# A change to a kernel

A Trainium2 kernel in Tile. Each change is traced through the code before it is run; then its result is given, and at the end why.

## The inputs

From the reference program:

~~~python
kernel_name = 'mk_hybrid_d2_jaxref_r8_948e2f'
~~~

The reference program's inputs, by name, type and shape:

~~~text
L0_attn_a_x: float32 [2, 1024, 128]
L0_attn_a_query_proj: float32 [16, 64, 128]
L0_attn_a_key_proj: float32 [128, 64]
L0_attn_a_value_proj: float32 [128, 64]
L0_attn_a_output_proj: float32 [128, 16, 64]
L0_attn_b_w_q: float32 [16, 64, 128]
L0_attn_b_w_k: float32 [16, 64, 128]
L0_attn_b_w_v: float32 [16, 64, 128]
L0_attn_b_w_o: float32 [128, 1024]
L0_ffn_weight: float32 [128, 128]
L0_ffn_bias: float32 [128]
L1_attn_a_Wq: float32 [128, 16, 64]
L1_attn_a_Wkv_down: float32 [128, 32]
L1_attn_a_Wk_up: float32 [32, 16, 64]
L1_attn_a_Wv_up: float32 [32, 16, 64]
L1_attn_a_Wout: float32 [16, 64, 128]
L1_attn_b_Q_w: float32 [16, 128, 64]
L1_attn_b_Q_b: float32 [16, 64]
L1_attn_b_K_w: float32 [16, 128, 64]
L1_attn_b_K_b: float32 [16, 64]
L1_attn_b_V_w: float32 [16, 128, 64]
L1_attn_b_V_b: float32 [16, 64]
L1_attn_b_O_w: float32 [16, 64, 128]
L1_attn_b_O_b: float32 [128]
L1_ffn_router: float32 [128, 8]
L1_ffn_experts_gate: float32 [8, 128, 64]
L1_ffn_experts_up: float32 [8, 128, 64]
L1_ffn_experts_down: float32 [8, 64, 128]
L1_ffn_shared_gate: float32 [128, 128]
L1_ffn_shared_up: float32 [128, 128]
L1_ffn_shared_down: float32 [128, 128]
~~~

## The kernel

This version passes the check below. Lines that stand in the diff are not repeated here, as marked.

~~~python
from collections import deque
from contextlib import ExitStack
import concourse.bass as bass
import concourse.tile as tile
from concourse import mybir
from concourse.masks import make_identity
from concourse._compat import with_exitstack
F32 = mybir.dt.float32
BF16 = mybir.dt.bfloat16
I32 = mybir.dt.int32
AF = mybir.ActivationFunctionType
ALU = mybir.AluOpType
AX = mybir.AxisListType
PSUM = bass.MemoryType.PSUM
P = 128
B, S, D = 2, 1024, 128
NT = S // P
H, DH = 16, 64
NPAIR = H // 2
QB = 512
NQB = S // QB
TPB = QB // P
AB = 256
NAB = S // AB
TPA = AB // P
NE, DE = 8, 64
LD = 32
MXB = 32
NEG = -float(2.0**100)
SCALE = 1.0 / 8.0
LAG = 2
@with_exitstack
def kernel_body(ctx: ExitStack, tc: tile.TileContext, a: dict, out: bass.AP):
    nc = tc.nc
# ... lines 35 to 48 stand in the diff
    for b in range(B):
        xb = xpool.tile([P, NT, D], F32, tag=f"x{b}", name=f"x{b}")
        for g in range(NT // TPB):
            nc.sync.dma_start(
                out=xb[:, g * TPB : (g + 1) * TPB, :],
                in_=a["x"][b, g * QB : (g + 1) * QB, :].rearrange("(t p) d -> p t d", p=P),
            )
        x_sb.append(xb)
    def load_attn(names):
        w = {}
        for key, src in names.items():
            ap = a[src]
            if key == "wo":
                t = wpool.tile([P, NPAIR, D], F32, tag="wo", name=f"wo_{src}")
                nc.sync.dma_start(out=t, in_=ap.rearrange("(c p) d -> p c d", p=P))
            elif key == "wk2":
                t = wpool.tile([D, 2, DH], F32, tag=key, name=f"{key}_{src}")
                for h in range(2):
                    nc.sync.dma_start(out=t[:, h, :], in_=ap)
            else:
                t = wpool.tile(list(ap.shape), F32, tag=key, name=f"{key}_{src}")
                nc.sync.dma_start(out=t, in_=ap)
            w[key] = t
        return w
    w_names = [
        {"wk2": "l0a_wk", "wv1": "l0a_wv", "wq": "l0a_wq"},
        {"wq": "l0b_wq", "wk": "l0b_wk", "wv": "l0b_wv"},
        {"wq": "l1a_wq", "wk": "l1a_wk", "wv": "l1a_wv"},
        {"wq": "l1b_wq", "wk": "l1b_wk", "wv": "l1b_wv"},
    ]
    wo_names = ["l0a_wo", "l0b_wo", "l1a_wo", "l1b_wo"]
    weights = {0: load_attn(w_names[0])}
    wo = {0: load_attn({"wo": wo_names[0]})["wo"]}
    ident = const.tile([P, P], F32, tag="ident", name="ident")
    make_identity(nc, ident)
    unit_f = work.tile([P, 2, P], F32, tag="f512", name="unit_f", bufs=6)
    over_f = work.tile([P, 2, P], F32, tag="f512", name="over_f", bufs=6)
    nc.gpsimd.memset(unit_f, 0.0)
    nc.gpsimd.memset(over_f, 0.0)
    for r in (slice(0, DH), slice(DH, P)):
        for f in range(2):
            nc.gpsimd.affine_select(
                out=unit_f[r, f, :], in_=unit_f[r, f, :], pattern=[[-1, P]],
                compare_op=ALU.not_equal, fill=1.0, base=f * DH, channel_multiplier=1,
            )
            nc.gpsimd.affine_select(
                out=over_f[r, f, :], in_=over_f[r, f, :], pattern=[[-1, P]],
                compare_op=ALU.is_ge, fill=NEG, base=f * DH, channel_multiplier=1,
            )
    unit = const.tile([P, 2, P], BF16, tag="unit", name="unit")
    over = const.tile([P, 2, P], BF16, tag="over", name="over")
    nc.vector.tensor_copy(unit, unit_f)
    nc.vector.tensor_copy(over, over_f)
    sel = const.tile([NE, NE // 2, 2, DE], F32, tag="sel", name="sel")
    nc.gpsimd.memset(sel, 1.0)
    nc.gpsimd.affine_select(
        out=sel, in_=sel, pattern=[[-2, NE // 2], [-1, 2], [0, DE]], compare_op=ALU.is_equal,
        fill=0.0, base=0, channel_multiplier=1,
    )
    lower = const.tile([P, NE, NE], F32, tag="lower", name="lower")
    nc.gpsimd.memset(lower, 1.0)
    nc.gpsimd.affine_select(
        out=lower, in_=lower, pattern=[[1, NE], [-1, NE]], compare_op=ALU.is_gt,
        fill=0.0, base=0, channel_multiplier=0,
    )
    def load_const(name, shape, src, eng=nc.gpsimd):
        t = const.tile(shape, F32, tag=name, name=name)
        eng.dma_start(out=t, in_=src)
        return t
    ffn_w = load_const("ffn_w", [P, D], a["ffn_w"])
    ffn_bias = load_const("ffn_bias", [P, D], a["ffn_b"].partition_broadcast(P))
# ... lines 120 to 126 stand in the diff
    m_up = load_const("m_up", [D, NE * DE], a["m_up"])
    m_down = load_const("m_down", [P, NE // 2, D], a["m_down"].rearrange("(c p) d -> p c d", p=P))
    m_sgate = load_const("m_sgate", [D, P], a["m_sgate"])
    m_sup = load_const("m_sup", [D, P], a["m_sup"])
    m_sdown = load_const("m_sdown", [P, D], a["m_sdown"])
    def layernorm(xt, nm):
        st = small.tile([P, TPB, nc.vector.BN_STATS_DIM], F32, tag="bst", name=f"bst_{nm}")
        mv = small.tile([P, TPB, 2], F32, tag="bmv", name=f"bmv_{nm}")
        for t in range(TPB):
            nc.vector.bn_stats(out=st[:, t, :], in_=xt[:, t, :])
            nc.vector.bn_aggr(out=mv[:, t, :], in_=st[:, t, :])
        va = small.tile([P, TPB], F32, tag="lnva", name=f"lnva_{nm}")
        y = small.tile([P, TPB], F32, tag="lny", name=f"lny_{nm}")
        t2 = small.tile([P, TPB], F32, tag="lnt", name=f"lnt_{nm}")
        nc.vector.tensor_scalar(out=va, in0=mv[:, :, 1], scalar1=1e-5, scalar2=None, op0=ALU.add)
        nc.vector.tensor_scalar(
            out=t2.bitcast(I32), in0=va.bitcast(I32), scalar1=1, scalar2=None,
            op0=ALU.arith_shift_right,
        )
        nc.vector.tensor_scalar(
            out=y.bitcast(I32), in0=t2.bitcast(I32), scalar1=-1.0, scalar2=float(0x5F3759DF),
            op0=ALU.mult, op1=ALU.add,
        )
        for _ in range(3):
            nc.gpsimd.tensor_tensor(out=t2, in0=y, in1=y, op=ALU.mult)
            nc.gpsimd.tensor_tensor(out=t2, in0=t2, in1=va, op=ALU.mult)
            nc.gpsimd.tensor_scalar(
# ... lines 154 to 166 stand in the diff
            nc.tensor.transpose(pt[:, t * P : (t + 1) * P], xn[:, t, :], ident)
        nc.scalar.copy(xT, pt)
    def group(b, g):
        return x_sb[b][:, g * TPB : (g + 1) * TPB, :]
    def mx_round(src, n, nm):
        nb = n // MXB
        blk = src.rearrange("p (c k) -> p c k", k=MXB)
        sc = small.tile([P, QB // MXB], F32, tag="mxs", name=f"mxs_{nm}")
        rs = small.tile([P, QB // MXB], F32, tag="mxr", name=f"mxr_{nm}")
        nc.vector.tensor_reduce(
            out=sc[:, :nb], in_=blk, axis=AX.X, op=ALU.max, apply_absolute_value=True
        )
        nc.vector.tensor_scalar(
            out=sc[:, :nb], in0=sc[:, :nb], scalar1=1.0 / 7.5, scalar2=1e-30,
            op0=ALU.mult, op1=ALU.max,
        )
        nc.vector.reciprocal(out=rs[:, :nb], in_=sc[:, :nb])
        def tmp(k):
            return work.tile([P, QB], F32, tag="f512", name=f"mx{k}_{nm}", bufs=6)[:, :n]
        y, m, t, r = tmp("y"), tmp("m"), tmp("t"), tmp("r")
        nc.vector.tensor_tensor(
            out=y.rearrange("p (c k) -> p c k", k=MXB), in0=blk,
            in1=rs[:, :nb].unsqueeze(2).to_broadcast([P, nb, MXB]), op=ALU.mult,
        )
        nc.vector.tensor_scalar(
# ... lines 192 to 199 stand in the diff
        yield None
        nc.vector.tensor_tensor(out=t, in0=r, in1=y, op=ALU.subtract)
        nc.vector.scalar_tensor_tensor(out=t, in0=t, scalar=16.0, in1=m, op0=ALU.mult, op1=ALU.is_ge)
        yield None
        nc.vector.scalar_tensor_tensor(out=t, in0=t, scalar=0.125, in1=m, op0=ALU.mult, op1=ALU.mult)
        nc.vector.tensor_tensor(out=r, in0=r, in1=t, op=ALU.subtract)
        nc.vector.tensor_tensor(
            out=y.rearrange("p (c k) -> p c k", k=MXB), in0=r.rearrange("p (c k) -> p c k", k=MXB),
            in1=sc[:, :nb].unsqueeze(2).to_broadcast([P, nb, MXB]), op=ALU.mult,
        )
        yield y
    ffn_wT = const.tile([P, D], F32, tag="ffn_wT", name="ffn_wT")
    def quantize_weight():
        for wd in mx_round(ffn_w, D, "w"):
            if wd is None:
                yield
        pw = ps_m.tile([P, QB], F32, tag="pm", name="pw")
        nc.tensor.transpose(pw[:, :D], wd, ident)
        nc.scalar.copy(ffn_wT, pw[:, :D])
        yield
# ... lines 220 to 233 stand in the diff
                po[:, t, :], lhsT=xT[:, t * P : (t + 1) * P], rhs=ffn_wT, start=True, stop=True
            )
        o = work.tile([P, TPB, D], F32, tag="t512", name=f"fo_{k}")
        nc.vector.tensor_tensor(
# ... lines 238 to 252 stand in the diff
                pr[:, t, :], lhsT=xT[:, t * P : (t + 1) * P], rhs=m_router, start=True, stop=True
            )
        mx = small.tile([P, TPB], F32, tag="rmx", name=f"rmx_{k}")
        nc.vector.tensor_reduce(out=mx, in_=pr, axis=AX.X, op=ALU.max)
        pb = small.tile([P, TPB, NE], F32, tag="rpb", name=f"rpb_{k}")
        nc.vector.tensor_tensor(
# ... lines 259 to 271 stand in the diff
        eq = work.tile([P, TPB, NE, NE], F32, tag="req", name=f"req_{k}", bufs=1)
        nc.vector.tensor_tensor(out=gt, in0=pj, in1=pe, op=ALU.is_gt)
        nc.vector.tensor_tensor(out=eq, in0=pj, in1=pe, op=ALU.is_equal)
# ... lines 275 to 281 stand in the diff
        coef = small.tile([P, TPB, NE], F32, tag="rcf", name=f"rcf_{k}")
        nc.vector.scalar_tensor_tensor(
            out=coef, in0=rank, scalar=1.5, in1=pb, op0=ALU.is_lt, op1=ALU.mult
        )
# ... lines 286 to 294 stand in the diff
            wu = m_up[:, c * P : (c + 1) * P] if c < NE // 2 else m_sup
            gg = ps_m.tile([P, QB], F32, tag="pm", name=f"gg_{k}_{c}")
            nc.tensor.matmul(gg, lhsT=wg, rhs=xT, start=True, stop=True)
            sg = work.tile([P, QB], F32, tag="t512", name=f"sg_{k}_{c}")
            nc.scalar.activation(sg, gg, AF.Tanh, scale=0.5)
# ... lines 300 to 306 stand in the diff
            nc.vector.scalar_tensor_tensor(
                out=hc, in0=sg, scalar=0.5, in1=uu, op0=ALU.mult, op1=ALU.mult
            )
            hid.append(hc)
            if c < NE // 2:
                cb = ps_m.tile([P, QB], F32, tag="pm", name=f"cb_{k}_{c}")
                nc.tensor.matmul(
                    cb, lhsT=sel[:, c].rearrange("e h d -> e (h d)"), rhs=coefT,
# ... lines 315 to 321 stand in the diff
                nc.tensor.matmul(
                    po[:, t, :], lhsT=hid[c][:, t * P : (t + 1) * P],
                    rhs=m_down[:, c, :] if c < NE // 2 else m_sdown,
# ... lines 325 to 337 stand in the diff
        dict(nm="c", causal=True, kind="latent", ffn=moe_group, fnm="m"),
        dict(nm="d", causal=True, kind="bias", ffn=moe_group, fnm="n"),
    ]
    xTs, kvs, attnT, qT, kT, vs = {}, {}, {}, {}, {}, {}
# ... lines 342 to 351 stand in the diff
        if L["kind"] == "latent":
            lT = work.tile([LD, S], F32, tag="latT", name=f"latT_{k}", bufs=2)
            for hf in range(NQB):
                pl = ps_m.tile([LD, QB], F32, tag="pm", name=f"pl_{k}_{hf}")
                cols = slice(hf * QB, (hf + 1) * QB)
                nc.tensor.matmul(pl, lhsT=wkvd, rhs=xT[:, cols], start=True, stop=True)
                nc.scalar.copy(lT[:, cols], pl)
                yield
            kvs[li, b] = lT
        if L["kind"] == "shared":
            kk = qkp.tile([P, S], F32, tag="k", name=f"k_{k}")
            for hf in range(NQB):
                pk = ps_m.tile([P, QB], F32, tag="pm", name=f"pk_{k}_{hf}")
                cols = slice(hf * QB, (hf + 1) * QB)
                nc.tensor.matmul(
                    pk, lhsT=w["wk2"].rearrange("p h d -> p (h d)"), rhs=xT[:, cols],
                    start=True, stop=True,
                )
                nc.scalar.copy(kk[:, cols], pk)
                yield
            v = qkp.tile([P, NT, 2, DH], F32, tag="v", name=f"v_{k}")
            pv = ps_m.tile([P, NT, DH], F32, tag="pm", name=f"pv_{k}")
            for t in range(NT):
                nc.tensor.matmul(
                    pv[:, t, :], lhsT=xT[:, t * P : (t + 1) * P], rhs=w["wv1"],
                    start=True, stop=True,
                )
            nc.scalar.copy(v[:, :, 0, :], pv)
            nc.vector.tensor_copy(v[:, :, 1, :], pv)
            yield
            for p in range(NPAIR):
                kT[li, b, p], vs[li, b, p] = kk, v
    def project(u):
        li, b, p = u
        L, w = layers[li], weights[li]
        k = f"{L['nm']}{b * NPAIR + p}"
        hd = slice(p * P, (p + 1) * P)
        q = qT[u] = qkp.tile([P, S], F32, tag="q", name=f"q_{k}")
        for hf in range(NQB):
            cols = slice(hf * QB, (hf + 1) * QB)
            pp = ps_m.tile([P, QB], F32, tag="pm", name=f"pq_{k}_{hf}")
            nc.tensor.matmul(
                pp, lhsT=w["wq"][:, hd], rhs=xTs[li, b][:, cols], start=True, stop=True
            )
            if L["kind"] == "bias":
                nc.vector.tensor_scalar(
                    out=q[:, cols], in0=pp, scalar1=b_q[:, p : p + 1], scalar2=SCALE,
                    op0=ALU.add, op1=ALU.mult,
                )
            else:
                nc.vector.tensor_scalar(
                    out=q[:, cols], in0=pp, scalar1=SCALE, scalar2=None, op0=ALU.mult
                )
            yield
        if L["kind"] == "shared":
            return
        kk = kT[u] = qkp.tile([P, S], F32, tag="k", name=f"k_{k}")
        for hf in range(NQB):
            cols = slice(hf * QB, (hf + 1) * QB)
            pp = ps_m.tile([P, QB], F32, tag="pm", name=f"pk_{k}_{hf}")
            nc.tensor.matmul(
                pp, lhsT=w["wk"][:, hd], rhs=kvs[li, b][:, cols], start=True, stop=True
            )
            if L["kind"] == "bias":
                nc.scalar.activation(kk[:, cols], pp, AF.Identity, bias=b_k[:, p : p + 1])
            else:
                nc.scalar.copy(kk[:, cols], pp)
            yield
        v = vs[u] = qkp.tile([P, NT, 2, DH], F32, tag="v", name=f"v_{k}")
        for hf in range(NQB):
            pv = ps_m.tile([P, TPB, P], F32, tag="pm", name=f"pv_{k}_{hf}")
            for t in range(TPB):
                kt = hf * TPB + t
                nc.tensor.matmul(
                    pv[:, t, :], lhsT=kvs[li, b][:, kt * P : (kt + 1) * P], rhs=w["wv"][:, hd],
# ... lines 427 to 437 stand in the diff
            yield
# ... lines 439 to 576 stand in the diff
        for g in range(NQB):
            yield from finish_group(li, b, g)
        finished.add((li, b))
        if b == B - 1 and li < 3:
            wo[li + 1] = load_attn({"wo": wo_names[li + 1]})["wo"]
        for g in range(NQB):
            yield from L["ffn"](L["fnm"], b, g, li == 3)
        if li < 3:
            yield from start_batch(li + 1, b)
# ... lines 586 to 621 stand in the diff
                for part in parts:
                    drain(part)
                parts = []
                if n + 1 < len(units):
                    nu = units[n + 1]
                    if nu[:2] != u[:2]:
                        if nu[0] not in weights:
                            weights[nu[0]] = load_attn(w_names[nu[0]])
                        while nu[:2] not in xTs:
# ... lines 631 to 658 stand in the diff
        "x": i["L0_attn_a_x"],
        "l0a_wq": i["L0_attn_a_query_proj"].transpose(2, 0, 1).reshape(dm, H * DH),
        "l0a_wk": i["L0_attn_a_key_proj"],
        "l0a_wv": i["L0_attn_a_value_proj"],
        "l0a_wo": i["L0_attn_a_output_proj"].transpose(1, 2, 0).reshape(H * DH, dm),
        "l0b_wq": i["L0_attn_b_w_q"].transpose(2, 0, 1).reshape(dm, H * DH),
        "l0b_wk": i["L0_attn_b_w_k"].transpose(2, 0, 1).reshape(dm, H * DH),
        "l0b_wv": i["L0_attn_b_w_v"].transpose(2, 0, 1).reshape(dm, H * DH),
        "l0b_wo": i["L0_attn_b_w_o"].transpose(1, 0),
        "ffn_w": i["L0_ffn_weight"],
        "ffn_b": i["L0_ffn_bias"],
        "l1a_wq": i["L1_attn_a_Wq"].reshape(dm, H * DH),
        "l1a_wkvd": i["L1_attn_a_Wkv_down"],
        "l1a_wk": i["L1_attn_a_Wk_up"].reshape(LD, H * DH),
        "l1a_wv": i["L1_attn_a_Wv_up"].reshape(LD, H * DH),
        "l1a_wo": i["L1_attn_a_Wout"].reshape(H * DH, dm),
        "l1b_wq": i["L1_attn_b_Q_w"].transpose(1, 0, 2).reshape(dm, H * DH),
        "l1b_wk": i["L1_attn_b_K_w"].transpose(1, 0, 2).reshape(dm, H * DH),
        "l1b_wv": i["L1_attn_b_V_w"].transpose(1, 0, 2).reshape(dm, H * DH),
# ... lines 678 to 684 stand in the diff
        "m_up": i["L1_ffn_experts_up"].transpose(1, 0, 2).reshape(dm, NE * DE),
        "m_down": i["L1_ffn_experts_down"].reshape(NE * DE, dm),
        "m_sgate": i["L1_ffn_shared_gate"],
        "m_sup": i["L1_ffn_shared_up"],
        "m_sdown": i["L1_ffn_shared_down"],
    }
def kernel(**inputs):
    import numpy as _np
    import concourse.bacc as _bacc
    import concourse.tile as _tile
    from concourse import mybir as _mybir
    from concourse.bass_utils import run_bass_kernel_spmd as _run
    nc = _bacc.Bacc("TRN2", target_bir_lowering=False, num_devices=1)
    arrays, aps = {}, {}
    for name, v in _layouts({n: _np.asarray(v) for n, v in inputs.items()}).items():
        v = _np.ascontiguousarray(v)
        arrays[f"in_{name}"] = v
        aps[name] = nc.dram_tensor(
            f"in_{name}", v.shape, _mybir.dt.from_np(v.dtype), kind="ExternalInput"
        ).ap()
    out = nc.dram_tensor("out_0", (B, S, D), _mybir.dt.float32, kind="ExternalOutput").ap()
    with _tile.TileContext(nc) as tc:
        kernel_body(tc, aps, out)
    r = _run(nc, [arrays], core_ids=[0])
    return r.results[0]["out_0"]
~~~

## The check

Each version is built for the chip and then run in the instruction-level simulator with its race detector on. The run must end, and the outputs must be finite and agree with the reference within bounds. A version can fail by a data race, a semaphore race, a deadlock, NaN or inf, wrong values, a read of memory that it has not written, or a refusal by the build. The simulator fills memory that was never written with NaN and refuses most reads of bytes that still belong to an earlier tile. Tile gives a tile its slot at its first write; tiles of one tag take their slots in the order in which the code first writes them, while other ready work may be reordered; a deadlock over slots is found when the kernel is built.

## Change 1, to the kernel above

~~~diff
--- before.py
+++ after.py
@@ -35,14 +35,14 @@
     const = ctx.enter_context(tc.tile_pool(name="const", bufs=1))
     wpool = ctx.enter_context(tc.tile_pool(name="attn_w", bufs=1))
     xpool = ctx.enter_context(tc.tile_pool(name="x", bufs=1))
-    lnp = ctx.enter_context(tc.tile_pool(name="ln", bufs=2))
+    lnp = ctx.enter_context(tc.tile_pool(name="ln", bufs=1))
     work = ctx.enter_context(tc.tile_pool(name="work", bufs=2))
     small = ctx.enter_context(tc.tile_pool(name="small", bufs=4))
     qkp = ctx.enter_context(tc.tile_pool(name="qk", bufs=2))
     attp = ctx.enter_context(tc.tile_pool(name="att", bufs=1))
     probp = ctx.enter_context(tc.tile_pool(name="prob", bufs=LAG + 1))
-    probTp = ctx.enter_context(tc.tile_pool(name="probT", bufs=4))
-    ps_s = ctx.enter_context(tc.tile_pool(name="ps_s", bufs=2, space=PSUM))
+    probTp = ctx.enter_context(tc.tile_pool(name="probT", bufs=1))
+    ps_s = ctx.enter_context(tc.tile_pool(name="ps_s", bufs=1, space=PSUM))
     ps_av = ctx.enter_context(tc.tile_pool(name="ps_av", bufs=1, space=PSUM))
     ps_m = ctx.enter_context(tc.tile_pool(name="ps_m", bufs=3, space=PSUM))
     x_sb = []
@@ -120,7 +120,7 @@
     wkvd = load_const("wkvd", [D, LD], a["l1a_wkvd"])
     b_q = load_const("b_q", [P, NPAIR], a["l1b_bq"])
     b_k = load_const("b_k", [P, NPAIR], a["l1b_bk"])
-    b_v = load_const("b_v", [P, H * DH], a["l1b_bv"].partition_broadcast(P))
+    b_v = load_const("b_v", [P, NPAIR], a["l1b_bv"])
     b_o = load_const("b_o", [P, D], a["l1b_bo"].partition_broadcast(P))
     m_router = load_const("m_router", [D, NE], a["m_router"])
     m_gate = load_const("m_gate", [D, NE * DE], a["m_gate"])
@@ -154,13 +154,14 @@
                 out=t2, in0=t2, scalar1=-0.5, scalar2=1.5, op0=ALU.mult, op1=ALU.add
             )
             nc.gpsimd.tensor_tensor(out=y, in0=y, in1=t2, op=ALU.mult)
+        yield None
         xn = lnp.tile([P, TPB, D], F32, tag="xn", name=f"xn_{nm}")
         for t in range(TPB):
             nc.vector.tensor_scalar(
                 out=xn[:, t, :], in0=xt[:, t, :], scalar1=mv[:, t, 0:1], scalar2=y[:, t : t + 1],
                 op0=ALU.subtract, op1=ALU.mult,
             )
-        return xn
+        yield xn
     def transpose_into(xT, xn, nm):
         pt = ps_m.tile([P, QB], F32, tag="pm", name=f"pt_{nm}")
         for t in range(TPB):
@@ -192,8 +193,8 @@
             out=m.bitcast(I32), in0=y.bitcast(I32), scalar1=0x7F800000, scalar2=None,
             op0=ALU.bitwise_and,
         )
+        yield None
         nc.vector.tensor_scalar(out=m, in0=m, scalar1=1.0, scalar2=None, op0=ALU.max)
-        yield None
         big = 1.5 * 2.0**20
         nc.vector.scalar_tensor_tensor(out=t, in0=m, scalar=big, in1=y, op0=ALU.mult, op1=ALU.add)
         nc.vector.scalar_tensor_tensor(out=r, in0=m, scalar=-big, in1=t, op0=ALU.mult, op1=ALU.add)
@@ -220,14 +221,15 @@
     def dense_group(nm, b, g, last):
         k = f"{nm}{b}{g}"
         xt = group(b, g)
-        xn = layernorm(xt, k)
-        yield
+        for xn in layernorm(xt, k):
+            yield 0.7
         for xd in mx_round(xn.rearrange("p t d -> p (t d)"), QB, k):
             if xd is None:
-                yield
+                yield 0.7
+        yield 0.7
         xT = lnp.tile([P, QB], F32, tag="xTf", name=f"xT_{k}")
         transpose_into(xT, xd.rearrange("p (t d) -> p t d", d=D), k)
-        yield
+        yield 0.7
         po = ps_m.tile([P, TPB, D], F32, tag="pm", name=f"po_{k}")
         for t in range(TPB):
             nc.tensor.matmul(
@@ -238,15 +240,15 @@
             out=o, in0=po, in1=ffn_bias.unsqueeze(1).to_broadcast([P, TPB, D]), op=ALU.add
         )
         nc.gpsimd.tensor_tensor(out=xt, in0=xt, in1=o, op=ALU.add)
-        yield
+        yield 0.7
     def moe_group(nm, b, g, last):
         k = f"{nm}{b}{g}"
         xt = group(b, g)
         xT = lnp.tile([P, QB], F32, tag="xTf", name=f"xT_{k}")
-        xn = layernorm(xt, k)
-        yield
+        for xn in layernorm(xt, k):
+            yield 0.6
         transpose_into(xT, xn, k)
-        yield
+        yield 0.6
         pr = ps_m.tile([P, TPB, NE], F32, tag="pm", name=f"pr_{k}")
         for t in range(TPB):
             nc.tensor.matmul(
@@ -259,13 +261,14 @@
             out=pb, in0=pr, in1=mx.unsqueeze(2).to_broadcast([P, TPB, NE]), op=ALU.subtract
         )
         nc.scalar.activation(pb, pb, AF.Exp)
+        yield 0.6
         sm = small.tile([P, TPB], F32, tag="rsm", name=f"rsm_{k}")
         nc.vector.tensor_reduce(out=sm, in_=pb, axis=AX.X, op=ALU.add)
         nc.vector.reciprocal(out=sm, in_=sm)
         nc.vector.tensor_tensor(
             out=pb, in0=pb, in1=sm.unsqueeze(2).to_broadcast([P, TPB, NE]), op=ALU.mult
         )
-        yield
+        yield 0.6
         pe = pb.unsqueeze(3).to_broadcast([P, TPB, NE, NE])
         pj = pb.unsqueeze(2).to_broadcast([P, TPB, NE, NE])
         gt = work.tile([P, TPB, NE, NE], F32, tag="rgt", name=f"rgt_{k}", bufs=1)
@@ -275,7 +278,7 @@
         nc.vector.tensor_tensor(
             out=eq, in0=eq, in1=lower.unsqueeze(1).to_broadcast([P, TPB, NE, NE]), op=ALU.mult
         )
-        yield
+        yield 0.6
         nc.vector.tensor_tensor(out=gt, in0=gt, in1=eq, op=ALU.add)
         rank = small.tile([P, TPB, NE], F32, tag="rrk", name=f"rrk_{k}")
         nc.vector.tensor_reduce(out=rank, in_=gt, axis=AX.X, op=ALU.add)
@@ -286,9 +289,9 @@
         pc = ps_m.tile([NE, QB], F32, tag="pm", name=f"pc_{k}")
         for t in range(TPB):
             nc.tensor.transpose(pc[:, t * P : (t + 1) * P], coef[:, t, :], ident)
-        coefT = work.tile([NE, QB], F32, tag="cfT", name=f"cfT_{k}")
+        coefT = work.tile([NE, QB], F32, tag="cfT", name=f"cfT_{k}", bufs=1)
         nc.scalar.copy(coefT, pc)
-        yield
+        yield 0.6
         hid = []
         for c in range(NE // 2 + 1):
             wg = m_gate[:, c * P : (c + 1) * P] if c < NE // 2 else m_sgate
@@ -300,7 +303,7 @@
             nc.vector.scalar_tensor_tensor(
                 out=sg, in0=sg, scalar=1.0, in1=gg, op0=ALU.add, op1=ALU.mult
             )
-            yield
+            yield 0.6
             uu = ps_m.tile([P, QB], F32, tag="pm", name=f"uu_{k}_{c}")
             nc.tensor.matmul(uu, lhsT=wu, rhs=xT, start=True, stop=True)
             hc = work.tile([P, QB], F32, tag="f512", name=f"hid_{k}_{c}", bufs=6)
@@ -315,7 +318,7 @@
                     start=True, stop=True,
                 )
                 nc.vector.tensor_tensor(out=hc, in0=hc, in1=cb, op=ALU.mult)
-            yield
+            yield 0.6
         po = ps_m.tile([P, TPB, D], F32, tag="pm", name=f"po_{k}")
         for t in range(TPB):
             for c in range(NE // 2 + 1):
@@ -325,13 +328,13 @@
                     start=(c == 0), stop=(c == NE // 2),
                 )
             if t % 2:
-                yield
+                yield 0.6
         nc.vector.tensor_tensor(out=xt, in0=xt, in1=po, op=ALU.add)
         if last:
             nc.sync.dma_start(
                 out=out[b, g * QB : (g + 1) * QB, :].rearrange("(t p) d -> p t d", p=P), in_=xt
             )
-        yield
+        yield 0.6
     layers = [
         dict(nm="a", causal=False, kind="shared", ffn=dense_group, fnm="f"),
         dict(nm="b", causal=True, kind="full", ffn=dense_group, fnm="g"),
@@ -342,10 +345,10 @@
     def start_batch(li, b):
         L, w = layers[li], weights.get(li)
         k = f"{L['nm']}{b}"
-        xT = lnp.tile([P, S], F32, tag="xT", name=f"xT_{k}")
+        xT = lnp.tile([P, S], F32, tag="xT", name=f"xT_{k}", bufs=2)
         for g in range(NQB):
-            xn = layernorm(group(b, g), f"{k}_{g}")
-            yield
+            for xn in layernorm(group(b, g), f"{k}_{g}"):
+                yield
             transpose_into(xT[:, g * QB : (g + 1) * QB], xn, f"{k}_{g}")
             yield
         xTs[li, b] = kvs[li, b] = xT
@@ -427,11 +430,7 @@
                     start=True, stop=True,
                 )
             o = v[:, hf * TPB : (hf + 1) * TPB].rearrange("p t h d -> p t (h d)")
-            if L["kind"] == "bias":
-                nc.vector.tensor_tensor(
-                    out=o, in0=pv, in1=b_v[:, hd].unsqueeze(1).to_broadcast([P, TPB, P]), op=ALU.add
-                )
-            elif hf == 0:
+            if hf == 0:
                 nc.scalar.copy(o, pv)
             else:
                 nc.vector.tensor_copy(o, pv)
@@ -439,138 +438,149 @@
     def tag_of(u):
         li, b, p = u
         return f"{layers[li]['nm']}{b * NPAIR + p}"
-    probT = {}
+    ROWS = [slice(h * DH, (h + 1) * DH) for h in range(2)]
+    FULL_STEPS = [[qt] for qt in range(NT)]
+    CAUSAL_STEPS = [[7], [6, 0], [5, 1], [4, 2], [3]]
+    FULL_BANKS = [[0, 1], [2, 3]]
+    CAUSAL_BANKS = [[0, 3], [1, 2]]
+    probT, pv_of = {}, {}
+    def keys(u, qt):
+        return qt + 1 if layers[u[0]]["causal"] else NT
     def scores(u, qts):
         causal = layers[u[0]]["causal"]
         k = f"{tag_of(u)}_{qts[0]}"
         q, kk = qT[u], kT[u]
-        sc = [
-            ps_s.tile([P, 2 * QB], F32, tag="sc", name=f"sc_{k}_{h}") for h in range(2)
-        ]
-        rows = [slice(h * DH, (h + 1) * DH) for h in range(2)]
-        at = {}
+        sc = ps_s.tile([P, 2, 2 * QB], F32, tag="sc", name=f"sc_{k}")
+        at, o = {}, 0
         for qt in qts:
-            at[qt] = o = {1: P, 3: QB}.get(qt, 0) if causal else 0
-            nk = (qt + 1) * P if causal else S
+            at[qt] = o
+            nk = keys(u, qt) * P
             for c0 in range(0, nk, QB):
                 c1 = min(c0 + QB, nk)
                 diag = causal and c1 == nk
-                for h, r in enumerate(rows):
+                for h, r in enumerate(ROWS):
                     nc.tensor.matmul(
-                        sc[h][:, o + c0 : o + c1], lhsT=q[r, qt * P : (qt + 1) * P],
+                        sc[:, h, o + c0 : o + c1], lhsT=q[r, qt * P : (qt + 1) * P],
                         rhs=kk[r, c0:c1], start=True, stop=not diag,
                     )
                 if diag:
                     d = o + nk - P
-                    for h, r in enumerate(rows):
+                    for h, r in enumerate(ROWS):
                         nc.tensor.matmul(
-                            sc[h][:, d : d + P], lhsT=unit[r, 0, :], rhs=over[r, 0, :],
+                            sc[:, h, d : d + P], lhsT=unit[r, 0, :], rhs=over[r, 0, :],
                             start=False, stop=False,
                         )
-                    for h, r in enumerate(rows):
+                    for h, r in enumerate(ROWS):
                         nc.tensor.matmul(
-                            sc[h][:, d + DH : d + P], lhsT=unit[r, 1, :], rhs=over[r, 1, DH:],
+                            sc[:, h, d + DH : d + P], lhsT=unit[r, 1, :], rhs=over[r, 1, DH:],
                             start=False, stop=True,
                         )
-        nq = len(qts)
-        nmax = small.tile([P, 2, nq], F32, tag="nmax", name=f"nmax_{k}")
-        tot = small.tile([P, 2, nq], F32, tag="tot", name=f"tot_{k}")
-        pr = probp.tile([P, 2, S], F32, tag="pr", name=f"pr_{k}")
-        for h in range(2):
-            for n, qt in enumerate(qts):
-                nk = (qt + 1) * P if causal else S
+            o += nk
+        nmax = small.tile([P, len(qts), 2], F32, tag="nmax", name=f"nmax_{k}")
+        for n, qt in enumerate(qts):
+            c = slice(at[qt], at[qt] + keys(u, qt) * P)
+            for hs in [slice(0, 2)] if n else [slice(0, 1), slice(1, 2)]:
                 nc.vector.tensor_reduce(
-                    out=nmax[:, h, n : n + 1], in_=sc[h][:, at[qt] : at[qt] + nk], axis=AX.X,
-                    op=ALU.max, negate=True,
-                )
-        for h in range(2):
-            for n, qt in enumerate(qts):
-                nk = (qt + 1) * P if causal else S
-                c = slice(at[qt], at[qt] + nk)
+                    out=nmax[:, n, hs], in_=sc[:, hs, c], axis=AX.X, op=ALU.max, negate=True
+                )
+        return dict(u=u, qts=qts, at=at, sc=sc, nmax=nmax, k=k)
+    def exponentials(st):
+        u, k = st["u"], st["k"]
+        tot = st["tot"] = small.tile([P, len(st["qts"]), 2], F32, tag="tot", name=f"tot_{k}")
+        pr = st["pr"] = probp.tile([P, 2, S], F32, tag="pr", name=f"pr_{k}")
+        for n, qt in enumerate(st["qts"]):
+            c = slice(st["at"][qt], st["at"][qt] + keys(u, qt) * P)
+            for h in range(2):
                 nc.scalar.activation(
-                    pr[:, h, c], sc[h][:, c], AF.Exp, bias=nmax[:, h, n : n + 1],
-                    accum_out=tot[:, h, n : n + 1],
-                )
-        return dict(u=u, qts=qts, at=at, pr=pr, tot=tot, k=k)
+                    pr[:, h, c], st["sc"][:, h, c], AF.Exp, bias=st["nmax"][:, n, h : h + 1],
+                    accum_out=tot[:, n, h : h + 1],
+                )
     def normalize(st):
-        causal = layers[st["u"][0]]["causal"]
-        pr, tot, k = st["pr"], st["tot"], st["k"]
-        rec = small.tile([P, 2, len(st["qts"])], F32, tag="rec", name=f"rec_{k}")
-        nc.vector.reciprocal(out=rec, in_=tot)
-        for h in range(2):
-            for n, qt in enumerate(st["qts"]):
-                nk = (qt + 1) * P if causal else S
-                c = slice(st["at"][qt], st["at"][qt] + nk)
+        u, pr, k = st["u"], st["pr"], st["k"]
+        rec = small.tile([P, len(st["qts"]), 2], F32, tag="rec", name=f"rec_{k}")
+        nc.vector.reciprocal(out=rec, in_=st["tot"])
+        for n, qt in enumerate(st["qts"]):
+            c = slice(st["at"][qt], st["at"][qt] + keys(u, qt) * P)
+            for h in range(2):
                 nc.gpsimd.tensor_scalar(
-                    out=pr[:, h, c], in0=pr[:, h, c], scalar1=rec[:, h, n : n + 1], scalar2=1.0,
+                    out=pr[:, h, c], in0=pr[:, h, c], scalar1=rec[:, n, h : h + 1], scalar2=1.0,
                     op0=ALU.mult, op1=ALU.mult,
                 )
     def transposes(st):
         u, pr = st["u"], st["pr"]
         causal = layers[u[0]]["causal"]
-        parts = []
+        parts = [
+            (qt, k0, min(k0 + 2, keys(u, qt)))
+            for qt in st["qts"] for k0 in range(0, keys(u, qt), 2)
+        ]
+        st["parts"], st["first"] = len(parts), (len(parts) + 1) // 2
+        yield
+        for n, (qt, k0, k1) in enumerate(parts):
+            qb, cols = qt // TPA, slice(qt % TPA * P, (qt % TPA + 1) * P)
+            if (u, qb) not in probT:
+                nk = (qb + 1) * TPA if causal else NT
+                full = nk > NT // 2 + 1
+                probT[u, qb] = probTp.tile(
+                    [P, 2, NT if full else nk, AB], F32, tag="prT" if full else f"prT{nk}",
+                    name=f"prT_{tag_of(u)}_{qb}", bufs=2 if full else 1,
+                )
+            pt = ps_m.tile([P, 2, 2, P], F32, tag="pm", name=f"pp_{tag_of(u)}_{qt}_{k0}")
+            for h in range(2):
+                for kt in range(k0, k1):
+                    c0 = st["at"][qt] + kt * P
+                    nc.tensor.transpose(pt[:, h, kt - k0, :], pr[:, h, c0 : c0 + P], ident)
+            o, i = probT[u, qb][:, :, k0:k1, cols], pt[:, :, : k1 - k0, :]
+            if n < st["first"]:
+                nc.scalar.copy(o, i)
+            else:
+                nc.vector.tensor_copy(o, i)
+            yield
+    def weigh(u, qb, bank, kt):
+        li, b, p = u
+        L = layers[li]
+        nkt = keys(u, (qb + 1) * TPA - 1)
+        order = sorted(bank, reverse=L["causal"] and bank[0] == 0)
+        order = sorted(bank, key=lambda x: done_order[L["causal"]].index(x))
+        if qb == order[0] and kt == 0:
+            pv_of[u] = ps_av.tile([P, 2, AB], F32, tag="av", name=f"av_{tag_of(u)}_{qb}")
+        av, n = pv_of[u], bank.index(qb)
+        c0 = max(0, kt - qb * TPA) * P if L["causal"] else 0
         for h in range(2):
-            for qt in st["qts"]:
-                nkt = qt + 1 if causal else NT
-                parts += [(h, qt, k0, min(k0 + TPB, nkt)) for k0 in range(0, nkt, TPB)]
-        for n, (h, qt, k0, k1) in enumerate(parts):
-            qb, cols = qt // TPA, slice(qt % TPA * P, (qt % TPA + 1) * P)
-            key = (u, h, qb)
-            if key not in probT:
-                probT[key] = probTp.tile(
-                    [P, NT, AB], F32, tag="prT", name=f"prT_{tag_of(u)}_{h}_{qb}"
-                )
-            pt = ps_m.tile([P, TPB, P], F32, tag="pm", name=f"pp_{tag_of(u)}_{h}_{qt}_{k0}")
-            for kt in range(k0, k1):
-                c0 = st["at"][qt] + kt * P
-                nc.tensor.transpose(pt[:, kt - k0, :], pr[:, h, c0 : c0 + P], ident)
-            if n < len(parts) / 2:
-                nc.scalar.copy(probT[key][:, k0:k1, cols], pt[:, : k1 - k0, :])
+            nc.tensor.matmul(
+                av[h * DH : (h + 1) * DH, n, c0:], lhsT=vs[u][:, kt, h, :],
+                rhs=probT[u, qb][:, h, kt, c0:], start=(kt == 0), stop=(kt == nkt - 1),
+            )
+        if qb == order[1] and kt == nkt - 1:
+            if u not in attnT:
+                before = (li, b - 1) if b else (li - 1, B - 1)
+                while before[0] >= 0 and before not in finished:
+                    some(side, 1)
+                attnT[u] = attp.tile([P, NAB, AB], F32, tag=f"at{p}", name=f"attnT_{tag_of(u)}")
+            o = attnT[u][:, bank[0] : bank[1] + 1 : bank[1] - bank[0], :]
+            if L["kind"] == "bias":
+                nc.scalar.activation(o, av, AF.Identity, bias=b_v[:, p : p + 1])
             else:
-                nc.vector.tensor_copy(probT[key][:, k0:k1, cols], pt[:, : k1 - k0, :])
-            yield
-    def weigh(u, qb):
-        li, b, p = u
-        causal = layers[li]["causal"]
-        v = vs[u]
-        k = f"{tag_of(u)}_{qb}"
-        av = ps_av.tile([P, AB], F32, tag="av", name=f"av_{k}")
-        nkt = (qb + 1) * TPA if causal else NT
-        for kt in range(nkt):
-            c0 = max(0, kt - qb * TPA) * P if causal else 0
-            for h in range(2):
-                nc.tensor.matmul(
-                    av[h * DH : (h + 1) * DH, c0:], lhsT=v[:, kt, h, :],
-                    rhs=probT[u, h, qb][:, kt, c0:], start=(kt == 0), stop=(kt == nkt - 1),
-                )
-            if kt == nkt - 1:
-                if qb == 0:
-                    attnT[u] = attp.tile([P, S], F32, tag=f"at{p}", name=f"attnT_{tag_of(u)}")
-                nc.scalar.copy(attnT[u][:, qb * AB : (qb + 1) * AB], av)
-            yield
+                nc.scalar.copy(o, av)
+    done_order = {True: [3, 0, 2, 1], False: [0, 1, 2, 3]}
     def finish_group(li, b, g):
         L = layers[li]
         k = f"{L['nm']}{b}_{g}"
-        po = ps_m.tile([P, TPB, D], F32, tag="pm", name=f"po_{k}")
         for t in range(TPB):
+            po = ps_m.tile([P, D], F32, tag="pm", name=f"po_{k}_{t}")
             r = slice((g * TPB + t) * P, (g * TPB + t + 1) * P)
             for p in range(NPAIR):
                 nc.tensor.matmul(
-                    po[:, t, :], lhsT=attnT[li, b, p][:, r], rhs=wo[li][:, p, :],
-                    start=(p == 0), stop=(p == NPAIR - 1),
-                )
-            if t < TPB - 1:
-                yield
-        xt = group(b, g)
-        if L["kind"] == "bias":
-            o = work.tile([P, TPB, D], F32, tag="t512", name=f"ao_{k}")
-            nc.vector.tensor_tensor(
-                out=o, in0=po, in1=b_o.unsqueeze(1).to_broadcast([P, TPB, D]), op=ALU.add
-            )
-            nc.gpsimd.tensor_tensor(out=xt, in0=xt, in1=o, op=ALU.add)
-        else:
-            nc.vector.tensor_tensor(out=xt, in0=xt, in1=po, op=ALU.add)
-        yield
+                    po, lhsT=attnT[li, b, p].rearrange("p n a -> p (n a)")[:, r],
+                    rhs=wo[li][:, p, :], start=(p == 0), stop=(p == NPAIR - 1),
+                )
+            xt = x_sb[b][:, g * TPB + t, :]
+            if L["kind"] == "bias":
+                o = work.tile([P, D], F32, tag="ao", name=f"ao_{k}_{t}")
+                nc.vector.tensor_tensor(out=o, in0=po, in1=b_o, op=ALU.add)
+                nc.gpsimd.tensor_tensor(out=xt, in0=xt, in1=o, op=ALU.add)
+            else:
+                nc.vector.tensor_tensor(out=xt, in0=xt, in1=po, op=ALU.add)
+            yield 0.5
     finished = set()
     def between(li, b):
         L = layers[li]
@@ -586,36 +596,53 @@
     units = [(li, b, p) for li in range(4) for b in range(B) for p in range(NPAIR)]
     steps = []
     for n, u in enumerate(units):
-        if layers[u[0]]["causal"]:
-            qtss = [[0, 1], [2, 3], [4], [5], [6], [7]]
-        else:
-            qtss = [[qt] for qt in range(NT)]
+        qtss = CAUSAL_STEPS if layers[u[0]]["causal"] else FULL_STEPS
         steps += [(n, u, qts, len(qtss) - i) for i, qts in enumerate(qtss)]
     def drain(gen):
         for _ in gen:
             pass
-    def some(queue, n):
-        while n and queue:
+    def some(queue, share):
+        while share > 0 and queue:
             try:
-                next(queue[0])
-                n -= 1
+                share -= next(queue[0]) or 1.0
             except StopIteration:
                 queue.popleft()
+        return share if queue else 0.0
     side, products, waiting, complete = deque(), deque(), deque(), {}
     def products_of(u, qb):
-        li, b, p = u
-        if qb == 0 and p == 0 and (li, b) != (0, 0):
-            before = (li, b - 1) if b else (li - 1, B - 1)
-            while before not in finished:
-                some(side, 1)
-        yield from weigh(u, qb)
-        if qb == NAB - 1 and p == NPAIR - 1:
-            side.append(between(li, b))
+        causal = layers[u[0]]["causal"]
+        bank = next(x for x in (CAUSAL_BANKS if causal else FULL_BANKS) if qb in x)
+        nkt = keys(u, (qb + 1) * TPA - 1)
+        ends = max(bank, key=done_order[causal].index) == qb
+        return [(u, qb, bank, kt, ends and kt == nkt - 1) for kt in range(nkt)]
+    def weigh_some(n, whole):
+        while n and products:
+            *part, end = products[0]
+            if end and not whole:
+                return n
+            products.popleft()
+            weigh(*part)
+            n -= 1
+            if end:
+                u = part[0]
+                if u[2] == NPAIR - 1 and part[1] in (1, 3) and part[1] == done_order[layers[u[0]]["causal"]][-1]:
+                    side.append(between(u[0], u[1]))
+                return n
+        return 0
+    ctx.enter_context(tc.manual_schedule())
     drain(start_batch(0, 0))
     side += [quantize_weight(), start_batch(0, 1)]
     drain(project(units[0]))
-    parts, last = [], -1
+    parts, last, share = [], -1, 0.0
     for n, u, qts, left in [*steps, *[(None, None, None, 1)] * LAG]:
+        tr = None
+        if n is None or len(waiting) >= LAG:
+            st = waiting.popleft()
+            tr = transposes(st)
+            next(tr)
+            for _ in range(st["first"]):
+                next(tr)
+        quota = 4 if tr else 0
         if n is not None:
             if n != last:
                 last = n
@@ -631,28 +658,35 @@
                             some(side, 1)
                     parts = [project(nu)]
                     more = 2 if layers[nu[0]]["kind"] == "shared" else 6
-            waiting.append(scores(u, qts))
-            normalize(waiting[-1])
-        if n is None or len(waiting) > LAG:
-            st = waiting.popleft()
-            for _ in transposes(st):
-                some(products, 1)
-            key = st["u"], st["qts"][0] // TPA
-            complete[key] = complete.get(key, 0) + len(st["qts"])
-            if complete[key] == TPA:
-                products.append(products_of(*key))
-        else:
-            some(products, 4)
+            new = scores(u, qts)
+        over_quota = weigh_some(min(2, quota), False)
+        quota -= min(2, quota) - over_quota
+        if tr:
+            drain(tr)
+        if n is not None:
+            exponentials(new)
+        quota = weigh_some(quota, True)
         if parts:
             for _ in range(-(-more // max(1, left - 1))):
                 if next(parts[0], 0) == 0:
                     parts = []
                     break
                 more -= 1
-        some(side, 2 if u is None or u[0] == 3 else 1)
+        share = some(side, 1.0 + share)
+        weigh_some(quota, False)
+        if tr:
+            u0, qts0 = st["u"], st["qts"]
+            for qt in qts0:
+                key = u0, qt // TPA
+                complete[key] = complete.get(key, 0) + 1
+                if complete[key] == TPA:
+                    products += products_of(*key)
+        if n is not None:
+            normalize(new)
+            waiting.append(new)
     while products or side:
-        some(products, 1)
-        some(side, 1)
+        weigh_some(1, True)
+        some(side, 0.1)
 def _layouts(i):
     dm = D
     return {
@@ -678,7 +712,7 @@
         "l1b_wo": i["L1_attn_b_O_w"].reshape(H * DH, dm),
         "l1b_bq": i["L1_attn_b_Q_b"].reshape(NPAIR, P).transpose(1, 0),
         "l1b_bk": i["L1_attn_b_K_b"].reshape(NPAIR, P).transpose(1, 0),
-        "l1b_bv": i["L1_attn_b_V_b"].reshape(H * DH),
+        "l1b_bv": i["L1_attn_b_V_b"].reshape(NPAIR, P).transpose(1, 0),
         "l1b_bo": i["L1_attn_b_O_b"],
         "m_router": i["L1_ffn_router"],
         "m_gate": i["L1_ffn_experts_gate"].transpose(1, 0, 2).reshape(dm, NE * DE),
~~~

### Trace

1. Hunks in order.
 - Pools: `ln` and `probT` drop to 1 buffer; `ps_s` drops to 1.
 - `b_v` becomes [P, NPAIR].
 - `layernorm` becomes a generator; one yield in `mx_round` moves.
 - `dense_group` and `moe_group` yield weights; `coefT` gets 1 buffer; `xT` keeps 2.
 - `project` drops the v bias.
 - `scores` uses one [P, 2, 1024] PSUM tile; `exponentials` is split off.
 - `transposes` fills a [P, 2, nk, AB] `probT`, and `weigh` fills a two-block `av`.
 - `finish_group` takes one po per t.
 - The main loop becomes quota-driven under `tc.manual_schedule()`.
 - The `l1b_bv` layout changes.

2. PSUM space. `sc` is 2×1024×4 = 8192 bytes, 4 banks. `av` is 2×256×4 = 2048 bytes, 1 bank. `ps_m` is 3 banks. The sum is 8 of 8, so it fits.

3. Do packed score groups clear each other? Step `[6, 0]` puts qt 6 in columns 0–895 and qt 0 in 896–1023. Chunks are 0–512, 512–896 and 896–1024, none crossing a bank. qt 6's last chunk and both mask matmuls are issued before qt 0's `start=True`. That start clears bits and not data, as the Trainium skill states on PSUM, and qt 6 accumulates no more. `[5, 1]` gives 768+256 and `[4, 2]` gives 640+384, with the same result. The two heads sit in different bank pairs.

4. The `av` bank. The causal completion order is qb 3, 0, 2, 1, which matches `done_order`. Bank `[0, 3]` runs all of qb 3's kt 0..7, then qb 0's kt 0..1. The second `start=(kt == 0)` arrives after qb 3's sum is complete. Heads write partitions 0–63 and 64–127, separate quadrants. The slice `0:4:3` gives blocks 0 and 3; `1:3:1` gives 1 and 2. Values are right.

5. v bias. Probabilities are normalized before weighing, so adding the bias after the sum is equal. Partition h*64+d of pair p matches `reshape(NPAIR, P).transpose(1, 0)`, and `b_v[:, p : p + 1]` is a [P,1] bias. Closed.

6. Generators. `for xn in layernorm(...)` leaves the last yielded tile in `xn`. The side queue runs its head generator to exhaustion, so single `xn`, `xTf` and `coefT` slots are not needed twice at once. The initial `start_batch(0, 0)` is drained before side begins.

7. `sc` and `pr`. `exponentials(new)` reads `sc` before the next iteration's `scores`, so one slot suffices in program order. `pr` has 3 slots; the popped one is drained before the new one is written.

8. `probT` slots, causal. `prT` holds qb 3 and qb 2 with 2 slots. qb 3 is opened at step 2 of its unit and qb 2 at step 4, when the predecessor qb 2 has already been weighed. `prT2` and `prT4` are likewise released earlier. Coming from layer a, qb 2 opens at step 4 while a's qb 3 is weighed in steps 2 and 3. These fit.

9. The `v` slots: `qkp` has `bufs=2` and `v = vs[u] = qkp.tile(... tag="v" ...)`. During unit u_n, `project` writes the v of u_{n+1}, so the v of u_{n-1} must have been released. Is its last `weigh` issued earlier?

10. Project timing in a causal unit, `more = 6`, `left` = 5, 4, 3, 2, 1. Step 0 takes ceil(6/4) = 2 (q). Step 1 takes ceil(4/3) = 2 (k). Step 2 takes ceil(2/2) = 1: the first half of v, `nc.scalar.copy(o, pv)`. Step 3 takes the second half.

11. Weigh timing. At step j the popped state is two steps old, so the last causal step `[3]` of u_{n-1} is transposed in step 1 of u_n and qb 1's 4 parts are appended at its end. Starting at step 4 of u_{n-1} with qb 3's 8 parts queued and quota 4:
 - Step 4: 4 issued, 4 left; qb 0's 2 are added.
 - Step 0 of u_n: 4 issued, 2 left; qb 2's 6 are added.
 - Step 1: qb 0's first part, its end part (after which the call returns), then two of qb 2; 4 left, plus qb 1's 4.
 - Step 2: the last 4 of qb 2; quota 0, qb 1's 4 left.
 - Step 3: qb 1's 4, the last of u_{n-1}.
 The v of u_{n+1} is therefore first written in step 2, and the last reader of the slot it needs is written in step 3.

12. First occurrence. In unit (1,0,0), step 2, v of (1,0,1) needs the slot of layer a's batch-1 v, since (0,0)'s slot went to (1,0,0). Unit (0,1,7)'s qb 3 is completed at the end of step 1 and its 8 parts run 4 in step 2 and 4 in step 3. The inversion is the same.

13. Can the engines get round it in written order? ScalarE stands at the v copy; the Trainium skill says its queue is strict FIFO. `pv` keeps one of 3 `pm` slots. Step 3 on PE begins with the transposes of `[6, 0]`: 4+1 = 5 parts, `first` = 3, all three copied out by `nc.scalar.copy`. Two take the remaining `pm` slots; the third needs a slot that only ScalarE can release. The releasing `weigh` matmuls stand behind it on PE. That is a cycle.

14. What would break the cycle is reordering: if ready copies of later `pt` could pass the v copy, PE would reach the weighs. Earlier code, without that line, left the scheduler free to defer the copy.

15. Other waits. `while before[0] >= 0 and before not in finished` runs side from outside any side generator, and `between` was appended at the previous batch's final end part, so it ends. `attnT` `at{p}` is then free. The `wq` reload follows the drained last project of the layer. moe's `po`, held across yields, takes one `pm` slot; the others turn over through the remaining two.

16. Weighing: arithmetic, banks and other slots close. The one fault found is the v slot order of steps 11 to 13, certain if written order holds and harmless if work may be reordered. The forecast is a slot deadlock found at build, with doubt resting on the meaning of `manual_schedule`.

Verdict before the run: it deadlocks (chance of passing: 36 in 100).

### Result

The version deadlocked.

~~~text
DeadlockException: Deadlock detected!
Tile wo_l0b_wo_7554 (needed by I-7555, InstDMACopy from kernel.py::63) is waiting for a slot of tag 'wo' of pool 'attn_w' (bufs=1); all of that tag's slots are held by wo_l0a_wo_107.
Tile pp_b0_6_4_7258 (needed by I-7259, InstMatmult from kernel.py::531) is waiting for a slot of tag 'pm' of pool 'ps_m' (bufs=3); all of that tag's slots are held by pp_b0_6_0_7246, pp_b0_6_2_7252, pv_b1_0_7234.
Tile v_b1_7233 (needed by I-7239, InstTensorCopy from kernel.py::434) is waiting for a slot of tag 'v' of pool 'qk' (bufs=2); all of that tag's slots are held by v_a1_962, v_b0_6880.
If the tiles on a line above must be live at the same time, raise bufs= for their tag or give some of them another tag.
  line 740, in kernel: with _tile.TileContext(nc) as tc:
~~~

## Trying a fix

Steps 9 to 13 already found this fault. `v_b1_7233` waits for a slot held by `v_a1_962` and `v_b0_6880`; `pv_b1_0_7234`, `pp_b0_6_0_7246` and `pp_b0_6_2_7252` hold all of `pm`, stopping `pp_b0_6_4_7258` ahead of the releasing weighs. Both v parts must follow those weighs.

~~~diff
--- before.py
+++ after.py
@@ -669,4 +669,8 @@
         if parts:
             for _ in range(-(-more // max(1, left - 1))):
+                if more <= 2 and layers[nu[0]]["kind"] != "shared" and any(
+                    part[0] == units[n - 1] for part in products
+                ):
+                    break
                 if next(parts[0], 0) == 0:
                     parts = []
~~~

In a causal unit step 2 now skips v, because qb 1's 4 parts of the previous unit are queued. Step 3 issues all 4 before its project parts, so both v halves follow the last reader, and `left` still lets them finish there. Layer a's qb 3 ends in the same step. No buffer is added, so space is unchanged. The risk is a slot order that this deadlock hid. Chance of passing: 77 in 100.

The patched version passed the check.

The pass confirms that holding back both v parts while `units[n - 1]` still has parts in `products` removes the deadlock, with no extra slot; no hidden second fault stopped this build. The patch cures the fault for the check, though the patched version was not run on a chip. It gives up the spread of v over steps 2 and 3. `drain(part)` at the next unit's start has no such guard. The pass also shows that the SBUF total fits, since the patch adds no tile.

## Why change 1 failed

The rule, from the message: a tile waits while all slots of its tag are held, so the last reader of the old tile must not depend, through its own queue, another queue or another slot, on anything that cannot run until the new tile is written. The original kernel had two `v` slots too, and no `tc.manual_schedule()`. Its six causal steps make the same formula take 2, 1, 1, 1, 1 parts, so its first `v` copy is written in step 3, after the last qb 3 part.

On a chip. The build stops while the instructions are being ordered, so no program exists and nothing reaches a chip.

The trace in hindsight. Steps 10 to 13 decided it, and they hold: the projection count, the qb 3 parts split 4 and 4 over two steps, and the third `pt` lacking a `pm` slot.

Step 14 left open whether work may be reordered past the v copy under `manual_schedule`. The failing run shows that no such reordering rescued the build. The patched version keeps that line and passes, so changing the written order of the projection parts was enough. The `wo` line of the message is a consequence: the load waits for the `finish_group` matmuls that read `wo_l0a_wo_107`, and those are written after the stuck `weigh` parts of layer a. The patched version showed no second fault.

To carry over. When a change re-paces interleaved generators under a manual schedule, list for each reused tag, with its `bufs` count, the step that first writes the new tile and the step that writes the last reader of the tile whose slot it takes. Where the reader comes later, check whether it, or work ahead of it on its queue, needs the waiting instruction, something behind that instruction on its queue, or a slot that either keeps held; here it was a PSUM slot.
